# Interleaved high/low token layout, dispatch semaphores split in halves, and reordering of the prologue and of the hand-over from the shared expert to the routed experts

A Trainium2 kernel in raw Bass, reviewed for correctness before it was run.

## The reference

~~~python
import numpy as np
import jax
import jax.numpy as jnp
def _softmax(x, axis=-1):
    return jax.nn.softmax(x, axis=axis)
def _gelu(x):
    return jax.nn.gelu(x, approximate=True)
def _silu(x):
    return jax.nn.silu(x)
def _sigmoid(x):
    return jax.nn.sigmoid(x)
def _layernorm(x, axis=-1, eps=1e-05):
    m = jnp.mean(x, axis=axis, keepdims=True)
    v = jnp.var(x, axis=axis, keepdims=True)
    return (x - m) / jnp.sqrt(v + eps)
def _scatter_add(tgt, idx, src, axis=0):
    return tgt.at[idx].add(src)
def _segment_sum(src, seg, n):
    return jax.ops.segment_sum(src, seg, n)
kernel_name = 'mk_xattn_ffn_d1_seqx_r4_36979a'
def setup_inputs(seed: int=0):
    np.random.seed(seed)
    _w = jnp.asarray
    def _rec_inputs():
        import jax
        import jax.numpy as jnp
        _rk = jax.random.key(seed)
        x = -0.0003929 + 0.9999 * jax.random.normal(jax.random.fold_in(_rk, 1), (8, 256, 256), jnp.float32)
        _lenS = 256 - jax.random.randint(jax.random.fold_in(_rk, 7), (8,), 0, max(1, 256 // 4) + 1, jnp.int32)
        _lenS2 = 256 - jax.random.randint(jax.random.fold_in(_rk, 8), (8,), 0, max(1, 256 // 4) + 1, jnp.int32)
        _ctx_1024P = jax.random.normal(jax.random.fold_in(_rk, 11), (8, 16, 256), jnp.float32)
        _ctx_1024c = jax.random.dirichlet(jax.random.fold_in(_rk, 511), 0.3 * jnp.ones((16,), jnp.float32), (8, 256))
        _ctx_1024t = jnp.einsum('bsk,bkd->bsd', _ctx_1024c, _ctx_1024P)
        _ctx_1024t = _ctx_1024t * jax.lax.rsqrt(jnp.mean(jnp.square(_ctx_1024t)) + 1e-12) * 0.953939
        ctx_1024 = 2.81802e-05 + 1.00001 * (_ctx_1024t + 0.3 * jax.random.normal(jax.random.fold_in(_rk, 611), (8, 256, 256), jnp.float32))
        _validS = jnp.arange(256)[None, :] < _lenS[:, None]
        _validS2 = jnp.arange(256)[None, :] < _lenS2[:, None]
        _causal = jnp.tril(jnp.ones((256, 256), dtype=bool))
        mask_BxSxS2_ff1 = jnp.where(jnp.ones((8, 256, 256), dtype=bool), 1.0, 0.0).astype(jnp.float32)
        mask_BxS2_ff1 = jnp.where(jnp.ones((8, 256), dtype=bool), 1.0, 0.0).astype(jnp.float32)
        return (x, ctx_1024, mask_BxSxS2_ff1, mask_BxS2_ff1)
    x, ctx_1024, mask_BxSxS2_ff1, mask_BxS2_ff1 = _rec_inputs()
    def _L0_xattn_setup():
        import jax, jax.numpy as jnp
        import numpy as np
        key = jax.random.key(seed)
        ks = jax.random.split(key, 5)
        B, S, D = (8, 512, 256)
        return {'query': jax.random.normal(ks[0], (B, S, D), dtype=jnp.float32), 'key': jax.random.normal(ks[1], (B, S, D), dtype=jnp.float32), 'value': jax.random.normal(ks[2], (B, S, D), dtype=jnp.float32), 'cell_mask': jnp.ones((B, S, S), dtype=jnp.float32), 'seq_mask': jnp.ones((B, S), dtype=jnp.float32), 'W_k': jax.random.normal(ks[3], (D, D), dtype=jnp.float32) * (1.0 / np.sqrt(D)), 'b_k': jnp.zeros((D,), dtype=jnp.float32), 'W_o': jax.random.normal(ks[4], (D, D), dtype=jnp.float32) * (1.0 / np.sqrt(D)), 'b_o': jnp.zeros((D,), dtype=jnp.float32)}
    _L0_xattn_all = _L0_xattn_setup()
    _L0_xattn_in = {k: v for k, v in _L0_xattn_all.items() if k in ('W_k', 'b_k', 'W_o', 'b_o')}
    del _L0_xattn_all
    def _L0_ffn_setup():
        import jax, jax.numpy as jnp
        import numpy as np
        EPS = 1e-05
        LN_EPS = 1e-05
        NUM_EXPERTS = 8
        TOP_K = 2
        HIDDEN = 256
        INTER = 512
        def _swiglu(x, wg, wu, wd):
            return jax.nn.silu(x @ wg) * (x @ wu) @ wd
        key = jax.random.key(seed)
        ks = jax.random.split(key, 10)
        B, S, H, I, E = (8, 1024, HIDDEN, INTER, NUM_EXPERTS)
        std_h = 1.0 / np.sqrt(H)
        std_i = 1.0 / np.sqrt(I)
        return {'x': jax.random.normal(ks[0], (B, S, H), dtype=jnp.float32), 'ln_scale': jnp.ones((H,), dtype=jnp.float32), 'ln_bias': jnp.zeros((H,), dtype=jnp.float32), 'gate_w': jax.random.normal(ks[1], (E, H), dtype=jnp.float32) * 0.01, 'Wg': jax.random.normal(ks[2], (E, H, I), dtype=jnp.float32) * std_h, 'Wu': jax.random.normal(ks[3], (E, H, I), dtype=jnp.float32) * std_h, 'Wd': jax.random.normal(ks[4], (E, I, H), dtype=jnp.float32) * std_i, 'sWg': jax.random.normal(ks[5], (H, I), dtype=jnp.float32) * std_h, 'sWu': jax.random.normal(ks[6], (H, I), dtype=jnp.float32) * std_h, 'sWd': jax.random.normal(ks[7], (I, H), dtype=jnp.float32) * std_i}
    _L0_ffn_all = _L0_ffn_setup()
    _L0_ffn_in = {k: v for k, v in _L0_ffn_all.items() if k in ('ln_scale', 'ln_bias', 'gate_w', 'Wg', 'Wu', 'Wd', 'sWg', 'sWu', 'sWd')}
    del _L0_ffn_all
    return {'x': x, 'ctx_1024': ctx_1024, 'mask_BxSxS2_ff1': mask_BxSxS2_ff1, 'mask_BxS2_ff1': mask_BxS2_ff1, 'L0_xattn_W_k': _L0_xattn_in['W_k'], 'L0_xattn_b_k': _L0_xattn_in['b_k'], 'L0_xattn_W_o': _L0_xattn_in['W_o'], 'L0_xattn_b_o': _L0_xattn_in['b_o'], 'L0_ffn_ln_scale': _L0_ffn_in['ln_scale'], 'L0_ffn_ln_bias': _L0_ffn_in['ln_bias'], 'L0_ffn_gate_w': _L0_ffn_in['gate_w'], 'L0_ffn_Wg': _L0_ffn_in['Wg'], 'L0_ffn_Wu': _L0_ffn_in['Wu'], 'L0_ffn_Wd': _L0_ffn_in['Wd'], 'L0_ffn_sWg': _L0_ffn_in['sWg'], 'L0_ffn_sWu': _L0_ffn_in['sWu'], 'L0_ffn_sWd': _L0_ffn_in['sWd']}
def reference(x, ctx_1024, mask_BxSxS2_ff1, mask_BxS2_ff1, L0_xattn_W_k, L0_xattn_b_k, L0_xattn_W_o, L0_xattn_b_o, L0_ffn_ln_scale, L0_ffn_ln_bias, L0_ffn_gate_w, L0_ffn_Wg, L0_ffn_Wu, L0_ffn_Wd, L0_ffn_sWg, L0_ffn_sWu, L0_ffn_sWd):
    import jax
    import jax.numpy as jnp
    def _L0_xattn_ref(query, key, value, cell_mask, seq_mask, W_k, b_k, W_o, b_o):
        import jax, jax.numpy as jnp
        import numpy as np
        k_proj = jnp.einsum('bkd,qd->bkq', key, W_k) + b_k
        scores = jnp.einsum('bqd,bkd->bqk', query, k_proj)
        scores = scores + jnp.log(cell_mask) + jnp.log(seq_mask)[:, None, :]
        p_attn = jax.nn.softmax(scores, axis=-1)
        x = jnp.einsum('bqk,bkd->bqd', p_attn, value)
        return jnp.einsum('bqd,od->bqo', x, W_o) + b_o
    def _L0_ffn_ref(x, ln_scale, ln_bias, gate_w, Wg, Wu, Wd, sWg, sWu, sWd):
        import jax, jax.numpy as jnp
        import numpy as np
        EPS = 1e-05
        LN_EPS = 1e-05
        NUM_EXPERTS = 8
        TOP_K = 2
        HIDDEN = 256
        INTER = 512
        def _swiglu(x, wg, wu, wd):
            return jax.nn.silu(x @ wg) * (x @ wu) @ wd
        B, S, H = x.shape
        xf = x.reshape(-1, H)
        mu = jnp.mean(xf, axis=-1, keepdims=True)
        var = jnp.var(xf, axis=-1, keepdims=True)
        xn = (xf - mu) * jax.lax.rsqrt(var + LN_EPS) * ln_scale + ln_bias
        logits = xn @ gate_w.T
        probs = jax.nn.softmax(logits, axis=-1)
        tk_probs, tk_idx = jax.lax.top_k(probs, TOP_K)
        tk_probs = tk_probs / (jnp.sum(tk_probs, axis=-1, keepdims=True) + EPS)
        onehot = tk_idx[..., None] == jnp.arange(NUM_EXPERTS)[None, None, :]
        w = jnp.sum(tk_probs[..., None] * onehot.astype(tk_probs.dtype), axis=1)
        out = _swiglu(xf, sWg, sWu, sWd)
        for e in range(NUM_EXPERTS):
            out = out + w[:, e:e + 1] * _swiglu(xf, Wg[e], Wu[e], Wd[e])
        return out.reshape(B, S, H)
    x = x + _L0_xattn_ref(_layernorm(x, axis=-1), ctx_1024, ctx_1024, mask_BxSxS2_ff1, mask_BxS2_ff1, L0_xattn_W_k, L0_xattn_b_k, L0_xattn_W_o, L0_xattn_b_o)
    x = x + _L0_ffn_ref(_layernorm(x, axis=-1), L0_ffn_ln_scale, L0_ffn_ln_bias, L0_ffn_gate_w, L0_ffn_Wg, L0_ffn_Wu, L0_ffn_Wd, L0_ffn_sWg, L0_ffn_sWu, L0_ffn_sWd)
    return x
_drawn_inputs = setup_inputs
def setup_inputs(seed=0):
    import zlib
    import numpy as np
    out = dict(_drawn_inputs(seed))
    spreads = {'L0_xattn_b_k': (0.0, 0.1),
     'L0_xattn_b_o': (0.0, 0.1),
     'L0_ffn_ln_scale': (1.0, 0.2),
     'L0_ffn_ln_bias': (0.0, 0.1)}
    factors = {}
    for name, (base, spread) in spreads.items():
        noise = np.random.default_rng([zlib.crc32(name.encode()), seed]).standard_normal(out[name].shape)
        drawn = base * np.exp(spread * noise) if base else spread * noise
        out[name] = jnp.asarray(drawn.astype(out[name].dtype))
    for name, factor in factors.items():
        out[name] = (out[name] * factor).astype(out[name].dtype)
    return out
~~~

## The kernel before

This version passed the check below.

Parts that the change does not touch are left out, as marked.

~~~python
from contextlib import ExitStack
import concourse.bass as bass
from concourse import mybir
from concourse.alu_op_type import AluOpType as ALU
ACT = mybir.ActivationFunctionType
AX = mybir.AxisListType
F32 = mybir.dt.float32
F16 = mybir.dt.float16
BF16 = mybir.dt.bfloat16
I32 = mybir.dt.int32
U32 = mybir.dt.uint32
P = 128
B, S, D = 8, 256, 256
QT = S // P
DC = D // P
T = B * QT
N = B * S
E, TOP_K = 8, 2
I = 512
IC = I // P
CH = D * I // P
ET = N * TOP_K // P + E - 1
ROW = D + 2
LN_EPS = 1e-5
EPS = 1e-5
TINY = 2.0 ** -64
MASKED = -1e30
SX, SW, SG, SH = 2.0 ** 8, 2.0 ** 6, 2.0 ** 8, 4.0
CHUNKS_A = 8
FIRST_CHUNKS = 3
ROUTED = 7
PADS = -(-ET // B)
# ... lines 33 to 37 left out
def xattn_moe_kernel(nc, x, ctx_kd, ctx_dk, cell_mask, seq_mask, wk_t, wo_t, b_o, cols, experts, dispatch, out):
    with ExitStack() as stack:
        def sb(name, shape, dt=F32):
            return stack.enter_context(nc.sbuf_tensor(name, shape, dt))
        def sem(name):
            return stack.enter_context(nc.semaphore(name))
        bank = [stack.enter_context(nc.psum_tensor(f"bank{i}", [P, 512], F32)) for i in range(8)]
        w_parts = sb("w_parts", [P, 2, 3 * (E + 1) * CH], F16)
        w_hi, w_lo = w_parts[:, 0, :], w_parts[:, 1, :]
        stage = [sb(f"stage{i}", [P, CH])[:, :] for i in range(2)]
        wk = sb("wk", [P, DC, D])
        wo = sb("wo", [P, DC, D])
        bo = sb("bo", [P, D])
        col = sb("col", [P, DC, 3 + E])
        gate_bias = sb("gate_bias", [P, DC, 2 * E])
        gate_s = sb("gate_s", [P, DC, E])
        gate_hi = sb("gate_hi", [P, DC, E], F16)
        gate_lo = sb("gate_lo", [P, DC, E], F16)
        ident = sb("ident", [P, P])
        ones_b = sb("ones_b", [P, P], BF16)
        before = sb("before", [P, P], BF16)
        desc = sb("desc", [P, E, T])
        tile_no = sb("tile_no", [1, ET, E], BF16)
        tiny = sb("tiny", [P, 1])
        x1 = sb("x1", [P, T, D])
        rows = sb("rows", [P, T, ROW])
        xt_hi = sb("xt_hi", [P, T, DC, P], F16)
        xt_lo = sb("xt_lo", [P, T, DC, P], F16)
        mv3 = sb("mv3", [P, T, 2])
        work = sb("work", [P, 15 * 512])
        slot = [work[:, i * 512:(i + 1) * 512] for i in range(15)]
        def two(ap):
            return ap.rearrange("p (t d) -> p t d", t=2)
        x_in = [two(slot[0]), two(slot[1])]
        c_kd = [two(slot[2]), two(slot[3])]
        c_dk = [two(slot[4]), two(slot[5])]
        cm = [two(slot[6]), two(slot[7])]
# ... lines 75 to 80 left out
        ones = slot[13][:, 0:P]
        pad_row = rows[:, T - 1, :]
        stats = sb("stats", [P, 4, 6])
        stats3 = sb("stats3", [P, 2, 6])
# ... lines 85 to 108 left out
        small = sb("small", [P, 12, T])
        ve3, r03, r23, rs3, nm3, m1, mx, m2, z, e2, w1, w2 = [small[:, i, :] for i in range(12)]
        sg_c = sb("sg_c", [P, 2, E])
        n_e = sb("n_e", [P, 4, E])
        n_int = sb("n_int", [P, 2, E], I32)
        posf = sb("posf", [P, T])
        pos = [sb(f"pos{i}", [P, T], U32) for i in range(2)]
        te_cmp = slot[13][0:1, 0:ET * E].rearrange("p (i e) -> p i e", e=E)
        te_f = slot[13][0:1, 320:320 + 2 * ET].rearrange("p (a i) -> p a i", a=2)
        te = sb("te", [1, ET], I32)
        wk_in, wo_in, cols_in = sem("wk_in"), sem("wo_in"), sem("cols_in")
        x_loaded = [sem(f"x_loaded{i}") for i in range(2)]
        kd_loaded = [sem(f"kd_loaded{i}") for i in range(2)]
        dk_loaded = [sem(f"dk_loaded{i}") for i in range(2)]
        cm_loaded = [sem(f"cm_loaded{i}") for i in range(2)]
        sm_loaded = sem("sm_loaded")
        w_loaded = [sem(f"w_loaded{i}") for i in range(2)]
        late_loaded = [sem(f"late_loaded{i}") for i in range(4)]
        xg_loaded = [sem(f"xg_loaded{i}") for i in range(4)]
        pads_written = sem("pads_written")
        rows_sent = [sem(f"rows_sent{i}") for i in range(2)]
        shared_stored = [sem(f"shared_stored{i}") for i in range(2)]
        added = sem("added")
        consts_made = sem("consts_made")
        tri_zero = sem("tri_zero")
        gates_made = sem("gates_made")
        gb_summed, gb_copied = sem("gb_summed"), sem("gb_copied")
        xln_ready, tx_done, xt_ready = sem("xln_ready"), sem("tx_done"), sem("xt_ready")
        k_done, kt_ready, s_done = sem("k_done"), sem("kt_ready"), sem("s_done")
        xb_ready, logm_made, seqm_ready, pen_ready, logm_ready = (
# ... lines 139 to 172 left out
        def _(sp):
# ... lines 174 to 186 left out
            def load_seq(b):
                at_least(sp, seqm_ready, b)
                sp.dma_start(sm[:, :], seq_mask[bass.ds(b, 1), :].to_broadcast([P, S])).then_inc(sm_loaded, 16)
            def load_chunk(c, q):
                at_least(sp, wlo_ready, c - 1)
# ... lines 192 to 197 left out
            load_seq(0)
            sp.dma_start(col[:, :, :], cols).then_inc(cols_in, 16)
            sp.dma_start(bo[:, :], b_o.to_broadcast([P, D])).then_inc(cols_in, 16)
            load_x(1, 1)
            load_dk(1, 1)
# ... lines 203 to 208 left out
            sp.wait_ge(consts_made, 3)
            sp.dma_start(out_v[T], rows[:, T - 1, 0:D]).then_inc(pads_written, 16)
            def pad(b):
                sp.dma_start(disp_v[bass.ds(b * PADS, PADS)].rearrange("i p r -> p i r"),
# ... lines 213 to 234 left out
            loads(B - 1, 1)
            def store_shared(s, q):
                sp.wait_ge(y_ready, s + 1)
                sp.dma_start(ix(out_v, s), y[q]).then_inc(shared_stored[q], 16)
            c0 = FIRST_CHUNKS + CHUNKS_A
            def load_late(t, m):
                at_least(sp, wlo_ready, c0 + 4 * t + m - 3)
                sp.dma_start(stage[stages[m]], experts[bass.ds(c0 + 4 * t + m, 1)].rearrange("o p d -> (o p) d")
                             ).then_inc(late_loaded[m], 16)
            sp.wait_ge(xln_ready, B)
            sp.wait_ge(xb_ready, B)
            sp.wait_ge(a_done, B)
            for m in range(4):
                load_late(0, m)
            for s in range(ROUTED - 1):
                store_shared(s, s % 2)
            with sp.Fori(1, (T - 1 - ROUTED) // 2) as turn:
                t = sp.snap(turn)
                for k in range(2):
                    store_shared(2 * t + ROUTED - 3 + k, (ROUTED - 1 + k) % 2)
                    load_late(t, 2 * k)
                    load_late(t, 2 * k + 1)
            for s in range(T - 4, T - 2):
                store_shared(s, s % 2)
            def load_rows(i, q):
                at_least(sp, h_ready, i + T - 3)
                sp.dma_start(xg[q], ix(disp_v, i)).then_inc(xg_loaded[q], 16)
            for i in range(2):
                sp.wait_ge(rows_sent[i], 16 * T)
            load_rows(0, 0)
            load_rows(1, 1)
            for s in (T - 2, T - 1):
                store_shared(s, s % 2)
            load_rows(2, 2)
            load_rows(3, 3)
            with sp.Fori(0, (ET - 3 - 4) // 4) as turn:
                i = sp.snap(turn * 4 + 4)
                for q in range(4):
                    load_rows(i + q, q)
            for i in range(ET - 3, ET):
                load_rows(i, i % 4)
        @block.gpsimd
        def _(pool):
            pool.sem_inc(row_ready, 1)
            pool.memset(tiny[:, :], TINY).then_inc(consts_made, 1)
            pool.memset(pad_row, 0.0).then_inc(tri_zero, 1)
            pool.wait_ge(tri_zero, 1)
            pool.iota(rows[:, T - 1, D + 1:D + 2].bitcast(I32), pattern=[[1, 1]], base=N, channel_multiplier=1
                      ).then_inc(consts_made, 1)
            pool.memset(ident[:, :], 0.0).then_inc(tri_zero, 1)
            pool.wait_ge(tri_zero, 2)
            pool.affine_select(out=ident[:, :], in_=ident[:, :], compare_op=ALU.not_equal, fill=1.0, base=0,
                               pattern=[[-1, P]], channel_multiplier=1).then_inc(consts_made, 1)
            def residual(b, q):
                pool.wait_ge(x_loaded[q], 8 * (b - q) + 16)
                pool.tensor_tensor(x1[:, bass.ds(b * QT, QT), :], x_in[q],
                                   bo[:, :].rearrange("p (o d) -> p o d", o=1).to_broadcast([P, QT, D]), ALU.add
                                   ).then_inc(xb_ready, 1)
            def keep_row(c):
                pool.wait_ge(xf_ready, c + 1)
                pool.tensor_copy(rows[:, bass.ds(c * QT, QT), 0:D], xf).then_inc(row_ready, 1)
            def masks(b, q):
                pool.wait_ge(logm_made, b + 1)
                alone(pool, pool_passed)
                pool.tensor_scalar(cm[q], cm[q], 0.0, MASKED, ALU.is_le, ALU.mult).then_inc(pen_ready, 1)
                pool.wait_ge(seqm_ready, b + 1)
                pool.wait_ge(pen_ready, b + 1)
                pool.tensor_tensor(log_m[:, :, :], log_m[:, :, :], cm[q], ALU.add).then_inc(pen_added, 1)
                pool.wait_ge(pen_added, b + 1)
                pool.tensor_tensor(log_m[:, :, :], log_m[:, :, :],
                                   sm_log[:, :].rearrange("p (o k) -> p o k", o=1).to_broadcast([P, QT, S]), ALU.add
                                   ).then_inc(logm_ready, 1)
            pool.wait_ge(cols_in, 32)
            residual(0, 0)
            pool.memset(ones, 1.0).then_inc(consts_made, 1)
            pool.memset(ones_b[:, :], 1.0).then_inc(consts_made, 1)
            pool.memset(before[:, :], 1.0).then_inc(tri_zero, 1)
            pool.wait_ge(tri_zero, 3)
            pool.affine_select(out=before[:, :], in_=before[:, :], compare_op=ALU.is_gt, fill=0.0, base=0,
                               pattern=[[1, P]], channel_multiplier=-1).then_inc(consts_made, 1)
            residual(1, 1)
            masks(0, 0)
            pool.iota(desc[:, :, :], pattern=[[-1, E], [0, T]], base=E, channel_multiplier=0,
                      allow_small_or_imprecise_dtypes=True).then_inc(consts_made, 1)
            pool.iota(tile_no[:, :, :], pattern=[[1, ET], [0, E]], base=0, channel_multiplier=0,
                      allow_small_or_imprecise_dtypes=True).then_inc(consts_made, 1)
            residual(2, 0)
            masks(1, 1)
            with pool.Fori(0, (B - 2 - 2) // 2) as turn:
                b = pool.snap(turn * 2 + 2)
                residual(b + 1, 1)
                masks(b, 0)
                keep_row(b - 2)
                residual(b + 2, 0)
                masks(b + 1, 1)
                keep_row(b - 1)
            residual(B - 1, 1)
            masks(B - 2, 0)
            keep_row(B - 4)
            masks(B - 1, 1)
            keep_row(B - 3)
            keep_row(B - 2)
            pool.wait_ge(pads_written, 16 * (B + 1))
            pool.iota(rows[:, :, D + 1:D + 2].bitcast(I32), pattern=[[P, T], [1, 1]], base=0, channel_multiplier=1
                      ).then_inc(consts_made, 1)
            keep_row(B - 1)
            pool.wait_ge(consts_made, 9)
            pool.wait_ge(row_ready, B + 1)
            pool.wait_ge(pos_ready, 1)
            for k in range(TOP_K):
                pool.wait_ge(w_ready, k + 1)
                for t in range(T):
                    pool.indirect_dma_start(dispatch, bass.IndirectOffsetOnAxis(pos[k][:, t:t + 1], 0),
                                            rows[:, t, :], None).then_inc(rows_sent[k], 16)
            for i in range(2):
                pool.wait_ge(shared_stored[i], 16 * T // 2)
            def add_rows(i, q):
                pool.wait_ge(y_ready, i + T + 1)
                at_least(pool, added, 16 * i)
                alone(pool, pool_passed)
                pool.indirect_dma_start(out, bass.IndirectOffsetOnAxis(tok[:, q:q + 1], 0), y[q], None,
                                        compute_op=ALU.add).then_inc(added, 16)
            add_rows(0, 0)
# ... lines 358 to 365 left out
        def _(act):
            act.preload_act_table_set("natural_log_exp_and_others")
            def split_hi(c, q, loaded=None, count=None):
                act.wait_ge(loaded or w_loaded[q], count if loaded else 8 * (c - q) + 16)
                act.activation(w_hi[:, bass.ds(c * CH, CH)], stage[q], ACT.Copy, scale=SW
                               ).then_inc(whi_ready, 1)
            def rough_rstd(n, a, z_):
# ... lines 373 to 382 left out
            def k_out(b):
                act.wait_ge(k_done, b + 1)
                for m in range(DC):
                    e = act.activation(k_t[:, m, :], two(bank[1][:, :])[:, m, :], ACT.Identity, bias=col[:, m, 2:3])
                e.then_inc(kt_ready, 1)
            def x_out(b):
                act.wait_ge(tx_done, b + 1)
                act.activation(x_t, two(bank[0][:, :]), ACT.Copy).then_inc(xt_ready, 1)
            def p_out(c):
                act.wait_ge(tp_done, c + 1)
                act.activation(p_t, two(bank[3][:, :]), ACT.Copy).then_inc(pt_ready, 1)
            def a_out(c):
                act.wait_ge(a_done, c + 1)
                act.activation(a_t, two(bank[4][:, :]), ACT.Copy).then_inc(at_ready, 1)
            def xf_hi(c):
                act.wait_ge(txf_done, c + 1)
                act.activation(xt_hi[:, bass.ds(c * QT, QT), :, :],
                               bank[6][:, :].rearrange("p (t c q) -> p t c q", t=QT, c=DC), ACT.Copy, scale=SX
                               ).then_inc(xhi_ready, 1)
            def logs(b, q):
                act.wait_ge(cm_loaded[q], 8 * (b - q) + 16)
                at_least(act, s_masked, b)
                act.activation(log_m[:, :, :], cm[q], ACT.Ln, bias=tiny[:, :])
                at_least(act, logm_ready, b)
                act.wait_ge(sm_loaded, 16 * b + 16)
                act.activation(sm_log[:, :], sm[:, :], ACT.Ln, bias=tiny[:, :]).then_inc(logm_made, 1)
            act.wait_ge(consts_made, 3)
            rough_rstd(1, 2, 4)
            act.wait_ge(cols_in, 32)
            def step(b, q):
                reg = not isinstance(b, int)
                if reg or 3 <= b:
                    xf_hi(b - 3)
                if reg or b < B:
                    logs(b, q)
                if reg or 1 <= b <= B:
                    exps(b - 1, 1 - q)
                if reg or 1 <= b <= CHUNKS_A:
                    split_hi(b + FIRST_CHUNKS - 1, q)
                if not reg and b == B:
                    p_out(b - 1)
                if reg or b < B + 2:
                    rough_rstd(b + 2, 0 if reg or b >= 2 else 2, 4 if reg or b + 1 < B else 2)
                if reg or 1 <= b < B:
                    p_out(b - 1)
                if reg or b < B:
                    x_out(b)
                    k_out(b)
                if reg or 1 <= b <= B:
                    a_out(b - 1)
            step(0, 0)
            for c in range(FIRST_CHUNKS):
                split_hi(c, c % 2)
            step(1, 1)
            step(2, 0)
            with act.Fori(0, (B - 1 - 3) // 2) as turn:
                b = act.snap(turn * 2 + 3)
                step(b, 1)
                step(b + 1, 0)
            step(B - 1, (B - 1) % 2)
            step(B, B % 2)
            def silu(n, q):
                act.wait_ge(g_done, n + 1)
                at_least(act, h_ready, n)
                act.activation(g_act, bank[2 * q][:, :], ACT.Silu, scale=1.0 / (SX * SW)).then_inc(act_ready, 1)
            def h_out(n):
                act.wait_ge(th_done, n + 1)
                at_least(act, d_done, n)
                act.activation(h_hi, bank[4][:, :], ACT.Copy).then_inc(hhi_ready, 1)
            def xe_out(i, q):
                act.wait_ge(tg_done, i + 1)
                act.activation(xe_hi[q], bank[6][:, 0:D].rearrange("p (c t) -> p c t", c=DC), ACT.Copy, scale=SX
                               ).then_inc(ghi_ready, 1)
            def y_out(n, r):
                act.wait_ge(d_done, n + 1)
                at_least(act, added, 16 * (n - T - 3))
                act.activation(y[r], bank[5][:, 0:D], ACT.Copy, scale=1.0 / (SH * SW)
                               ).then_inc(y_ready, 1)
            act.preload_act_table(ACT.Silu)
# ... lines 462 to 472 left out
            act.preload_act_table(ACT.Silu)
            for s in range(2, ROUTED):
                h_out(s - 1)
                silu(s, s % 2)
                if s == ROUTED - 3:
                    act.preload_act_table_set("natural_log_exp_and_others")
                    act.wait_ge(d_ready, 1)
                    act.activation(expo, tmp, ACT.Exp).then_inc(expo_ready, 1)
                    act.preload_act_table(ACT.Silu)
            c0 = FIRST_CHUNKS + CHUNKS_A
            with act.Fori(0, (T - 1 - ROUTED) // 2) as turn:
                t = act.snap(turn)
                for k in range(2):
                    h_out(2 * t + ROUTED + k - 1)
                    silu(2 * t + ROUTED + k, (ROUTED + k) % 2)
                    for m in (2 * k, 2 * k + 1):
                        split_hi(c0 + 4 * t + m, stages[m], late_loaded[m], 16 * t + 16)
            h_out(T - 2)
            xe_out(0, 0)
            silu(T - 1, 1)
            def expert(i, k, more=True, y_too=True):
                h_out(i + T - 1)
                if more:
                    xe_out(i + 1, (k + 1) % 2)
                silu(i + T, k % 2)
                if y_too:
                    y_out(i + T - 1, (k + 3) % 4)
            expert(0, 0, y_too=False)
            act.wait_ge(shared_stored[0], 16 * T // 2)
# ... lines 502 to 513 left out
        def _(dve):
            def split_lo(c, q):
                dve.wait_ge(whi_ready, c + 1)
                dve.scalar_tensor_tensor(w_lo[:, bass.ds(c * CH, CH)], stage[q], SW,
# ... lines 518 to 601 left out
                alone(dve, dve_passed)
                for t in range(QT):
                    i = dve.bn_aggr(mv_xf[:, t, :], stats3[:, t, :])
                i.then_inc(mvx_ready, 1)
            def keep_means(c):
                dve.wait_ge(mvx_ready, c + 1)
                dve.tensor_copy(mv3[:, bass.ds(c * QT, QT), :], mv_xf[:, :, :]).then_inc(mv3_ready, 1)
            def xf_lo(c):
                dve.wait_ge(xhi_ready, c + 1)
                dve.scalar_tensor_tensor(xt_lo[:, bass.ds(c * QT, QT), :, :].rearrange("p t c q -> p (t c q)"),
                                         bank[6][:, :], SX,
                                         xt_hi[:, bass.ds(c * QT, QT), :, :].rearrange("p t c q -> p (t c q)"),
                                         ALU.mult, ALU.subtract).then_inc(xlo_ready, 1)
            norms(1, None, None, 0, 0)
            dve.wait_ge(cols_in, 32)
            for c in range(DC):
                dve.tensor_scalar(gate_bias[:, c, 0:E], col[:, c, 3:3 + E], col[:, c, 0:1], None, ALU.mult)
                i = dve.tensor_scalar(gate_bias[:, c, E:2 * E], col[:, c, 3:3 + E], col[:, c, 1:2], None, ALU.mult)
            i.then_inc(gates_made, 1)
            dve.wait_ge(gates_made, 1)
            dve.tensor_scalar(gate_hi[:, :, :], gate_bias[:, :, 0:E], SG, None, ALU.mult).then_inc(gates_made, 1)
            dve.wait_ge(gates_made, 2)
            dve.scalar_tensor_tensor(gate_lo[:, :, :], gate_bias[:, :, 0:E], SG, gate_hi[:, :, :],
                                     ALU.mult, ALU.subtract).then_inc(gates_made, 1)
            def step(b, q):
                reg = not isinstance(b, int)
                if reg or 1 <= b <= B:
                    add_mask(b - 1)
                if reg or 3 <= b:
                    xf_lo(b - 3)
                if reg or 1 <= b <= B:
                    max_of(b - 1)
                def before_means():
                    if reg or b < B:
                        seq_penalty(b)
                def before_roots():
                    if reg or b < B:
                        seq_penalty_added(b)
                    if reg or 3 <= b:
                        keep_means(b - 3)
                norms(b + 2, b - 2 if reg or b >= 2 else None, q, b + 1 if reg or b + 1 < B else None, 1 - q,
                      before_means, before_roots)
                if reg or 2 <= b:
                    xf_stats(b - 2)
                if reg or 1 <= b <= CHUNKS_A:
                    split_lo(b + FIRST_CHUNKS - 1, q)
                if reg or 2 <= b:
                    xf_means(b - 2)
            step(0, 0)
            for c in range(FIRST_CHUNKS):
                split_lo(c, c % 2)
            step(1, 1)
            dve.wait_ge(gb_summed, 1)
            dve.tensor_copy(sg_c[:, :, :], bank[7][:, P:P + 2 * E].rearrange("p (a e) -> p a e", a=2)
                            ).then_inc(gb_copied, 1)
            step(2, 0)
            with dve.Fori(0, (B - 1 - 3) // 2) as turn:
                b = dve.snap(turn * 2 + 3)
                step(b, 1)
                step(b + 1, 0)
            step(B - 1, (B - 1) % 2)
            step(B, B % 2)
            def h_mul(n, q, scalar, row=None):
                dve.wait_ge(u_done, n + 1)
                dve.wait_ge(act_ready, n + 1)
                at_least(dve, th_done, n)
                if row is not None:
                    dve.tensor_copy(tok[:, row:row + 1], xg[row][:, D + 1:D + 2].bitcast(U32))
                dve.scalar_tensor_tensor(h, bank[2 * q + 1][:, :], scalar, g_act, ALU.mult, ALU.mult
# ... lines 671 to 740 left out
            def positions():
                then(dve.tensor_tensor(offs, offs, over_tiles(n_e[:, 3, :]), ALU.add))
                then(dve.tensor_tensor(offs, offs, bank[7][:, 3 * P:4 * P].rearrange("p (e t) -> p e t", e=E), ALU.add))
                for k, one in enumerate((one1, one2)):
                    then(dve.tensor_tensor(tmp, offs, one, ALU.mult))
                    then(dve.tensor_reduce(posf[:, :], by_tile(tmp), AX.X, ALU.add))
                    i = dve.tensor_copy(pos[k][:, :], posf[:, :])
                    then(i)
            def weights_and_tiles():
# ... lines 750 to 757 left out
                then(dve.tensor_reduce(e2, by_tile(tmp), AX.X, ALU.add))
                then(dve.scalar_tensor_tensor(z, z, EPS, e2, ALU.mult, ALU.add))
                then(dve.tensor_scalar(z, z, 1.0, None, ALU.add))
                then(dve.reciprocal(w1, z))
                then(dve.tensor_tensor(w2, w1, e2, ALU.mult))
                dve.wait_ge(row_ready, B + 1)
                dve.tensor_scalar(rows[:, :, D], w1, SH / (SX * SW), None, ALU.mult).then_inc(w_ready, 1)
            shared_scale = SH / (SX * SW)
            c0 = FIRST_CHUNKS + CHUNKS_A
            def second_weights():
                dve.wait_ge(rows_sent[0], 16 * T)
                dve.tensor_scalar(rows[:, :, D], w2, SH / (SX * SW), None, ALU.mult).then_inc(w_ready, 1)
            def shared(s, q, meanwhile):
                h_low(s - 1)
                h_mul(s, q, shared_scale)
                meanwhile()
                y_shared(s - 1, 1 - q)
            def shared_and_split(first, count):
                with dve.Fori(0, count // 2) as turn:
                    t = dve.snap(turn + (first - ROUTED) // 2)
                    for k in range(2):
                        def split_two():
                            for m in (2 * k, 2 * k + 1):
                                split_lo(c0 + 4 * t + m, stages[m])
                        shared(2 * t + ROUTED + k, (first + k) % 2, split_two)
            h_mul(0, 0, shared_scale)
            xf_lo(B - 2)
            norms(B + 3, B - 1, (B - 1) % 2, None, None, lambda: keep_means(B - 2), lambda: h_low(0))
            xf_stats(B - 1)
            xf_means(B - 1)
            keep_means(B - 1)
            third_norm()
            h_mul(1, 1, shared_scale)
            y_shared(0, 0)
            xf_lo(B - 1)
            for s, part in enumerate((logits, choices, places, positions, weights_and_tiles), 2):
                shared(s, s % 2, part)
            shared_and_split(ROUTED, 4)
            second_weights()
            shared_and_split(ROUTED + 4, 4)
            h_low(T - 2)
            xe_low(0, 0)
            h_mul(T - 1, 1, shared_scale)
            y_shared(T - 2, 0)
            def expert(i, k, more=True):
                h_low(i + T - 1)
                if more:
                    xe_low(i + 1, (k + 1) % 2)
                at_least(dve, added, 16 * (i - 3))
                h_mul(i + T, k % 2, xg[k][:, D:D + 1], k)
            expert(0, 0)
            y_shared(T - 1, 1)
# ... lines 810 to 819 left out
        def _(pe):
            pe.wait_ge(consts_made, 3)
            def transposes(dst, src):
                for c in range(2):
                    for t in range(2):
                        i = pe.transpose(dst[:, c, t * P:(t + 1) * P], src[:, t, c * P:(c + 1) * P], ident[:, :])
                return i
            def products(dst, lhs, rhs):
                for m in range(2):
                    for c in range(2):
                        i = pe.matmul(dst[:, m, :], lhs[:, c, m * P:(m + 1) * P], rhs[:, c, :],
                                      start=(c == 0), stop=(c == 1))
                return i
            def xf_trans(c):
                pe.wait_ge(xf_ready, c + 1)
                for t in range(QT):
                    for m in range(DC):
                        i = pe.transpose(bank[6][:, (t * DC + m) * P:(t * DC + m + 1) * P],
                                         xf[:, t, m * P:(m + 1) * P], ident[:, :])
                i.then_inc(txf_done, 1)
            def gate_products(c):
                pe.wait_ge(xlo_ready, c + 1)
                for t in range(QT):
                    pair = [(xt_hi, gate_hi), (xt_hi, gate_lo), (xt_lo, gate_hi)]
                    for m in range(DC):
                        for j, (a, g) in enumerate(pair):
                            i = pe.matmul(bank[7][:, bass.ds((c * QT + t) * E, E)],
                                          a[:, bass.ds(c * QT + t, 1), m, :].rearrange("p o q -> p (o q)"),
                                          g[:, m, :], start=(m == 0 and j == 0), stop=(m == DC - 1 and j == 2))
                i.then_inc(lg_done, 1)
            def step(b, q):
                reg = not isinstance(b, int)
                s1, s2, s3, s4 = reg or b < B, reg or 1 <= b <= B, reg or 2 <= b <= B + 1, reg or 3 <= b
                if s4:
                    xf_trans(b - 3)
                if s3:
                    pe.wait_ge(at_ready, b - 1)
                    at_least(pe, x1_ready, b - 2)
# ... lines 858 to 898 left out
            step(B, B % 2)
            def three(dst, pairs, last):
                n = len(pairs)
                for j, (a_hi, a_lo, w) in enumerate(pairs):
                    for m, (a, part) in enumerate(((a_hi, 0), (a_hi, 1), (a_lo, 0))):
                        i = pe.matmul(dst, a, w[:, part, :], start=(j == 0 and m == 0), stop=(j == n - 1 and m == 2))
                i.then_inc(last, 1)
            def gate_up(n, q, xh, xl, w, between):
                at_least(pe, act_ready, n - 1)
                three(bank[2 * q][:, :], [(xh(c), xl(c), w[:, :, c * I:(c + 1) * I]) for c in range(DC)], g_done)
                between()
                at_least(pe, h_ready, n - 1)
                three(bank[2 * q + 1][:, :],
                      [(xh(c), xl(c), w[:, :, CH + c * I:CH + (c + 1) * I]) for c in range(DC)], u_done)
            def h_trans(n):
                pe.wait_ge(h_ready, n + 1)
                at_least(pe, hlo_ready, n)
                for j in range(IC):
                    i = pe.transpose(bank[4][:, j * P:(j + 1) * P], h[:, j * P:(j + 1) * P], ident[:, :])
                i.then_inc(th_done, 1)
            def rows_trans(i_, k):
                pe.wait_ge(xg_loaded[k], 4 * (i_ - k) + 16)
                at_least(pe, glo_ready, i_)
                for c in range(DC):
                    i = pe.transpose(bank[6][:, c * P:(c + 1) * P], xg[k][:, c * P:(c + 1) * P], ident[:, :])
                i.then_inc(tg_done, 1)
            def down(n, w):
                pe.wait_ge(hlo_ready, n + 1)
                at_least(pe, y_ready, n)
                three(bank[5][:, 0:D],
                      [(h_hi[:, j * P:(j + 1) * P], h_lo[:, j * P:(j + 1) * P],
                        w[:, :, 2 * CH + j * D:2 * CH + (j + 1) * D])
                       for j in range(IC)], d_done)
            w_shared = w_parts[:, :, 0:3 * CH]
            def shared(s, q, between):
                gate_up(s, q,
                        lambda c: xt_hi[:, bass.ds(s, 1), c, :].rearrange("p o q -> p (o q)"),
                        lambda c: xt_lo[:, bass.ds(s, 1), c, :].rearrange("p o q -> p (o q)"), w_shared, between)
            def count_rows():
                pe.wait_ge(both_ready, 1)
                pe.wait_ge(consts_made, 6)
                flat = both[:, :, :].rearrange("p e t -> p (e t)")
                pe.matmul(bank[7][:, 2 * P:3 * P], ones_b[:, :], flat, start=True, stop=True)
                pe.matmul(bank[7][:, 3 * P:4 * P], before[:, :], flat, start=True, stop=True).then_inc(cum_done, 1)
            def shared_and_down(s, q):
                shared(s, q, lambda: h_trans(s - 1))
                down(s - 1, w_shared)
            pe.wait_ge(wlo_ready, 3)
            shared(0, 0, lambda: None)
            step(B + 1, (B + 1) % 2)
            pe.wait_ge(x1_ready, B)
            shared_and_down(1, 1)
            xf_trans(B - 1)
            shared(2, 0, lambda: h_trans(1))
            gate_products(B - 1)
            down(1, w_shared)
            shared_and_down(3, 1)
            shared_and_down(4, 0)
            count_rows()
            for s in range(5, ROUTED):
                shared_and_down(s, s % 2)
            with pe.Fori(0, (T - 1 - ROUTED) // 2) as turn:
                s = pe.snap(turn * 2 + ROUTED)
                for k in range(2):
                    shared_and_down(s + k, (ROUTED + k) % 2)
            def last_between():
                h_trans(T - 2)
                rows_trans(0, 0)
            shared(T - 1, 1, last_between)
            down(T - 2, w_shared)
            pe.wait_ge(pos_ready, 1)
            pe.wait_ge(wlo_ready, 3 * (E + 1))
            def weights(i):
                off = pe.value_load(te[0:1, bass.ds(i, 1)], min_val=3 * CH, max_val=3 * E * CH)
                return w_parts[:, :, bass.ds(off, 3 * CH)]
            def expert_gate_up(i, k, w):
                pe.wait_ge(glo_ready, i + 1)
                def between():
                    h_trans(i + T - 1)
                    if not isinstance(i, int) or i + 1 < ET:
                        rows_trans(i + 1, (k + 1) % 4)
                gate_up(i + T, k % 2, lambda c: xe_hi[k % 2][:, c, :], lambda c: xe_lo[k % 2][:, c, :], w, between)
            def pairs(j, first, count, w_down, w_up):
                w_mid = None
                for k in range(count):
                    down(j + k + T - 1, w_down)
                    expert_gate_up(j + k + 1, (first + k + 1) % 4, w_up)
                    if k + 1 < count:
                        w_down = weights(j + k) if k == 0 else w_mid
                        w_mid, w_up = w_up, weights(j + k + 2)
                return w_up
# ... lines 990 to 998 left out
def kernel(**inputs):
# ... lines 1000 to 1026 left out
    args = [nc.dram_tensor(k, v.shape, _mybir.dt.from_np(v.dtype), kind="ExternalInput").ap()
            for k, v in arrays.items()]
    dispatch = nc.dram_tensor("dispatch", (B * PADS * P, ROW), _mybir.dt.float32, kind="Internal").ap()
    out = nc.dram_tensor("out_0_dram", (N + P, D), _mybir.dt.float32, kind="ExternalOutput").ap()
# ... lines 1031 to 1034 left out
~~~

## The change

The change stores the fp16 high and low parts of the tokens in one tensor `xt`, so that one dynamic slice per tile serves both parts. It splits the dispatch completion into four semaphores, so the second routing weight can be written for half of the tiles while the other half is still being sent. It moves the first mask and the third weight chunk to points where their inputs have arrived. At the hand-over it puts the last shared tile's activation and product ahead of the first routed tile's transpose, and lets SP issue the four first row loads together.

~~~diff
--- before.py
+++ after.py
@@ -60,10 +60,9 @@
         tile_no = sb("tile_no", [1, ET, E], BF16)
         tiny = sb("tiny", [P, 1])
         x1 = sb("x1", [P, T, D])
         rows = sb("rows", [P, T, ROW])
-        xt_hi = sb("xt_hi", [P, T, DC, P], F16)
-        xt_lo = sb("xt_lo", [P, T, DC, P], F16)
+        xt = sb("xt", [P, T, 2, DC, P], F16)
         mv3 = sb("mv3", [P, T, 2])
         work = sb("work", [P, 15 * 512])
         slot = [work[:, i * 512:(i + 1) * 512] for i in range(15)]
         def two(ap):
@@ -125,9 +124,9 @@
         w_loaded = [sem(f"w_loaded{i}") for i in range(2)]
         late_loaded = [sem(f"late_loaded{i}") for i in range(4)]
         xg_loaded = [sem(f"xg_loaded{i}") for i in range(4)]
         pads_written = sem("pads_written")
-        rows_sent = [sem(f"rows_sent{i}") for i in range(2)]
+        rows_sent = [sem(f"rows_sent{i}") for i in range(4)]
         shared_stored = [sem(f"shared_stored{i}") for i in range(2)]
         added = sem("added")
         consts_made = sem("consts_made")
         tri_zero = sem("tri_zero")
@@ -258,16 +257,14 @@
                 store_shared(s, s % 2)
             def load_rows(i, q):
                 at_least(sp, h_ready, i + T - 3)
                 sp.dma_start(xg[q], ix(disp_v, i)).then_inc(xg_loaded[q], 16)
-            for i in range(2):
-                sp.wait_ge(rows_sent[i], 16 * T)
-            load_rows(0, 0)
-            load_rows(1, 1)
-            for s in (T - 2, T - 1):
-                store_shared(s, s % 2)
-            load_rows(2, 2)
-            load_rows(3, 3)
+            store_shared(T - 2, (T - 2) % 2)
+            for i in range(4):
+                sp.wait_ge(rows_sent[i], 16 * T // 2)
+            for i in range(4):
+                load_rows(i, i)
+            store_shared(T - 1, (T - 1) % 2)
             with sp.Fori(0, (ET - 3 - 4) // 4) as turn:
                 i = sp.snap(turn * 4 + 4)
                 for q in range(4):
                     load_rows(i + q, q)
@@ -303,18 +300,18 @@
                 pool.wait_ge(pen_added, b + 1)
                 pool.tensor_tensor(log_m[:, :, :], log_m[:, :, :],
                                    sm_log[:, :].rearrange("p (o k) -> p o k", o=1).to_broadcast([P, QT, S]), ALU.add
                                    ).then_inc(logm_ready, 1)
-            pool.wait_ge(cols_in, 32)
-            residual(0, 0)
             pool.memset(ones, 1.0).then_inc(consts_made, 1)
             pool.memset(ones_b[:, :], 1.0).then_inc(consts_made, 1)
             pool.memset(before[:, :], 1.0).then_inc(tri_zero, 1)
             pool.wait_ge(tri_zero, 3)
             pool.affine_select(out=before[:, :], in_=before[:, :], compare_op=ALU.is_gt, fill=0.0, base=0,
                                pattern=[[1, P]], channel_multiplier=-1).then_inc(consts_made, 1)
+            masks(0, 0)
+            pool.wait_ge(cols_in, 32)
+            residual(0, 0)
             residual(1, 1)
-            masks(0, 0)
             pool.iota(desc[:, :, :], pattern=[[-1, E], [0, T]], base=E, channel_multiplier=0,
                       allow_small_or_imprecise_dtypes=True).then_inc(consts_made, 1)
             pool.iota(tile_no[:, :, :], pattern=[[1, ET], [0, E]], base=0, channel_multiplier=0,
                       allow_small_or_imprecise_dtypes=True).then_inc(consts_made, 1)
@@ -341,12 +338,13 @@
             pool.wait_ge(consts_made, 9)
             pool.wait_ge(row_ready, B + 1)
             pool.wait_ge(pos_ready, 1)
             for k in range(TOP_K):
-                pool.wait_ge(w_ready, k + 1)
-                for t in range(T):
-                    pool.indirect_dma_start(dispatch, bass.IndirectOffsetOnAxis(pos[k][:, t:t + 1], 0),
-                                            rows[:, t, :], None).then_inc(rows_sent[k], 16)
+                for half in range(2):
+                    pool.wait_ge(w_ready, 1 if k == 0 else 2 + half)
+                    for t in range(half * T // 2, (half + 1) * T // 2):
+                        pool.indirect_dma_start(dispatch, bass.IndirectOffsetOnAxis(pos[k][:, t:t + 1], 0),
+                                                rows[:, t, :], None).then_inc(rows_sent[2 * k + half], 16)
             for i in range(2):
                 pool.wait_ge(shared_stored[i], 16 * T // 2)
             def add_rows(i, q):
                 pool.wait_ge(y_ready, i + T + 1)
@@ -395,9 +393,9 @@
                 act.wait_ge(a_done, c + 1)
                 act.activation(a_t, two(bank[4][:, :]), ACT.Copy).then_inc(at_ready, 1)
             def xf_hi(c):
                 act.wait_ge(txf_done, c + 1)
-                act.activation(xt_hi[:, bass.ds(c * QT, QT), :, :],
+                act.activation(xt[:, bass.ds(c * QT, QT), 0, :, :],
                                bank[6][:, :].rearrange("p (t c q) -> p t c q", t=QT, c=DC), ACT.Copy, scale=SX
                                ).then_inc(xhi_ready, 1)
             def logs(b, q):
                 act.wait_ge(cm_loaded[q], 8 * (b - q) + 16)
@@ -416,8 +414,10 @@
                 if reg or b < B:
                     logs(b, q)
                 if reg or 1 <= b <= B:
                     exps(b - 1, 1 - q)
+                if not reg and b == 1:
+                    split_hi(2, 0)
                 if reg or 1 <= b <= CHUNKS_A:
                     split_hi(b + FIRST_CHUNKS - 1, q)
                 if not reg and b == B:
                     p_out(b - 1)
@@ -430,10 +430,10 @@
                     k_out(b)
                 if reg or 1 <= b <= B:
                     a_out(b - 1)
             step(0, 0)
-            for c in range(FIRST_CHUNKS):
-                split_hi(c, c % 2)
+            for c in range(2):
+                split_hi(c, c)
             step(1, 1)
             step(2, 0)
             with act.Fori(0, (B - 1 - 3) // 2) as turn:
                 b = act.snap(turn * 2 + 3)
@@ -487,10 +487,10 @@
                     silu(2 * t + ROUTED + k, (ROUTED + k) % 2)
                     for m in (2 * k, 2 * k + 1):
                         split_hi(c0 + 4 * t + m, stages[m], late_loaded[m], 16 * t + 16)
             h_out(T - 2)
+            silu(T - 1, 1)
             xe_out(0, 0)
-            silu(T - 1, 1)
             def expert(i, k, more=True, y_too=True):
                 h_out(i + T - 1)
                 if more:
                     xe_out(i + 1, (k + 1) % 2)
@@ -607,11 +607,11 @@
                 dve.wait_ge(mvx_ready, c + 1)
                 dve.tensor_copy(mv3[:, bass.ds(c * QT, QT), :], mv_xf[:, :, :]).then_inc(mv3_ready, 1)
             def xf_lo(c):
                 dve.wait_ge(xhi_ready, c + 1)
-                dve.scalar_tensor_tensor(xt_lo[:, bass.ds(c * QT, QT), :, :].rearrange("p t c q -> p (t c q)"),
-                                         bank[6][:, :], SX,
-                                         xt_hi[:, bass.ds(c * QT, QT), :, :].rearrange("p t c q -> p (t c q)"),
+                dve.scalar_tensor_tensor(xt[:, bass.ds(c * QT, QT), 1, :, :],
+                                         bank[6][:, :].rearrange("p (t c q) -> p t c q", t=QT, c=DC), SX,
+                                         xt[:, bass.ds(c * QT, QT), 0, :, :],
                                          ALU.mult, ALU.subtract).then_inc(xlo_ready, 1)
             norms(1, None, None, 0, 0)
             dve.wait_ge(cols_in, 32)
             for c in range(DC):
@@ -642,15 +642,17 @@
                 norms(b + 2, b - 2 if reg or b >= 2 else None, q, b + 1 if reg or b + 1 < B else None, 1 - q,
                       before_means, before_roots)
                 if reg or 2 <= b:
                     xf_stats(b - 2)
+                if not reg and b == 1:
+                    split_lo(2, 0)
                 if reg or 1 <= b <= CHUNKS_A:
                     split_lo(b + FIRST_CHUNKS - 1, q)
                 if reg or 2 <= b:
                     xf_means(b - 2)
             step(0, 0)
-            for c in range(FIRST_CHUNKS):
-                split_lo(c, c % 2)
+            for c in range(2):
+                split_lo(c, c)
             step(1, 1)
             dve.wait_ge(gb_summed, 1)
             dve.tensor_copy(sg_c[:, :, :], bank[7][:, P:P + 2 * E].rearrange("p (a e) -> p a e", a=2)
                             ).then_inc(gb_copied, 1)
@@ -763,11 +765,12 @@
                 dve.wait_ge(row_ready, B + 1)
                 dve.tensor_scalar(rows[:, :, D], w1, SH / (SX * SW), None, ALU.mult).then_inc(w_ready, 1)
             shared_scale = SH / (SX * SW)
             c0 = FIRST_CHUNKS + CHUNKS_A
-            def second_weights():
-                dve.wait_ge(rows_sent[0], 16 * T)
-                dve.tensor_scalar(rows[:, :, D], w2, SH / (SX * SW), None, ALU.mult).then_inc(w_ready, 1)
+            def second_weights(half):
+                dve.wait_ge(rows_sent[half], 16 * T // 2)
+                t = slice(half * T // 2, (half + 1) * T // 2)
+                dve.tensor_scalar(rows[:, t, D], w2[:, t], SH / (SX * SW), None, ALU.mult).then_inc(w_ready, 1)
             def shared(s, q, meanwhile):
                 h_low(s - 1)
                 h_mul(s, q, shared_scale)
                 meanwhile()
@@ -791,14 +794,16 @@
             y_shared(0, 0)
             xf_lo(B - 1)
             for s, part in enumerate((logits, choices, places, positions, weights_and_tiles), 2):
                 shared(s, s % 2, part)
-            shared_and_split(ROUTED, 4)
-            second_weights()
+            shared_and_split(ROUTED, 2)
+            second_weights(0)
+            shared_and_split(ROUTED + 2, 2)
+            second_weights(1)
             shared_and_split(ROUTED + 4, 4)
             h_low(T - 2)
+            h_mul(T - 1, 1, shared_scale)
             xe_low(0, 0)
-            h_mul(T - 1, 1, shared_scale)
             y_shared(T - 2, 0)
             def expert(i, k, more=True):
                 h_low(i + T - 1)
                 if more:
@@ -838,15 +843,15 @@
                                          xf[:, t, m * P:(m + 1) * P], ident[:, :])
                 i.then_inc(txf_done, 1)
             def gate_products(c):
                 pe.wait_ge(xlo_ready, c + 1)
+                tokens = xt[:, bass.ds(c * QT, QT)]
+                dst = bank[7][:, bass.ds(c * QT * E, QT * E)]
                 for t in range(QT):
-                    pair = [(xt_hi, gate_hi), (xt_hi, gate_lo), (xt_lo, gate_hi)]
                     for m in range(DC):
-                        for j, (a, g) in enumerate(pair):
-                            i = pe.matmul(bank[7][:, bass.ds((c * QT + t) * E, E)],
-                                          a[:, bass.ds(c * QT + t, 1), m, :].rearrange("p o q -> p (o q)"),
-                                          g[:, m, :], start=(m == 0 and j == 0), stop=(m == DC - 1 and j == 2))
+                        for j, (part, g) in enumerate(((0, gate_hi), (0, gate_lo), (1, gate_hi))):
+                            i = pe.matmul(dst[:, t * E:(t + 1) * E], tokens[:, t, part, m, :], g[:, m, :],
+                                          start=(m == 0 and j == 0), stop=(m == DC - 1 and j == 2))
                 i.then_inc(lg_done, 1)
             def step(b, q):
                 reg = not isinstance(b, int)
                 s1, s2, s3, s4 = reg or b < B, reg or 1 <= b <= B, reg or 2 <= b <= B + 1, reg or 3 <= b
@@ -930,11 +935,10 @@
                         w[:, :, 2 * CH + j * D:2 * CH + (j + 1) * D])
                        for j in range(IC)], d_done)
             w_shared = w_parts[:, :, 0:3 * CH]
             def shared(s, q, between):
-                gate_up(s, q,
-                        lambda c: xt_hi[:, bass.ds(s, 1), c, :].rearrange("p o q -> p (o q)"),
-                        lambda c: xt_lo[:, bass.ds(s, 1), c, :].rearrange("p o q -> p (o q)"), w_shared, between)
+                tokens = xt[:, bass.ds(s, 1)].rearrange("p o m c q -> p (o m) c q")
+                gate_up(s, q, lambda c: tokens[:, 0, c, :], lambda c: tokens[:, 1, c, :], w_shared, between)
             def count_rows():
                 pe.wait_ge(both_ready, 1)
                 pe.wait_ge(consts_made, 6)
                 flat = both[:, :, :].rearrange("p e t -> p (e t)")
@@ -960,12 +964,10 @@
             with pe.Fori(0, (T - 1 - ROUTED) // 2) as turn:
                 s = pe.snap(turn * 2 + ROUTED)
                 for k in range(2):
                     shared_and_down(s + k, (ROUTED + k) % 2)
-            def last_between():
-                h_trans(T - 2)
-                rows_trans(0, 0)
-            shared(T - 1, 1, last_between)
+            shared(T - 1, 1, lambda: h_trans(T - 2))
+            rows_trans(0, 0)
             down(T - 2, w_shared)
             pe.wait_ge(pos_ready, 1)
             pe.wait_ge(wlo_ready, 3 * (E + 1))
             def weights(i):
~~~

## The check

The check is the build for the chip, then a run in the instruction-level simulator with its race detector on. The run must end, and the outputs must be finite and agree with the reference within bounds. The ways it can end:

A. it passes
B. a data race: two accesses to the same memory (SBUF, PSUM or DRAM) that nothing orders, a PSUM bank conflict among them
C. a semaphore race: a wait that different increments can meet, or an increment or clear that is not ordered with a wait and can change what the wait sees
D. deadlock or hang: instructions wait on each other for ever, whether the build finds the cycle, the simulator stops, or the run times out
E. NaN or inf turns up in an output or on the way
F. wrong values: finite, but they differ from the reference by more than the check allows
G. a read of memory that was never written or still holds another tile's data, or an access out of bounds
H. the build refuses the kernel: no space, an operand or instruction that the hardware rules do not allow, or a check of the builder such as low-precision accumulation
I. the chip stops the program with an error

## The review, before the run

**Least trusted: the hand-over on SP.** The new SP order is `store_shared(T - 2, (T - 2) % 2)`, four waits on `rows_sent`, `load_rows(0..3)`, then `store_shared(T - 1, ...)`. With T = 16, `store_shared(14)` begins with `sp.wait_ge(y_ready, s + 1)`, so SP stops until `y_ready` is 15. Behind that wait sits `load_rows(0, 0)`, the only source of the first increment of `xg_loaded[0]`.

Who brings `y_ready` to 15:
- On DVE, `y_shared(0, 0)` gives 1.
- `shared(2..6)` gives `y_shared(1..5)`, for a total of 6.
- The three `shared_and_split` calls (2 + 2 + 4 tiles) give `y_shared(6..13)`, for a total of 14.
- The fifteenth is `y_shared(T - 2, 0)`. It follows `h_low(T - 2)`, `h_mul(T - 1, 1, shared_scale)` and `xe_low(0, 0)`.
- ACT's `y_out` increments only for routed tiles, which come later.

What stands in front of it:
- `y_shared(14)` needs PE's `down(T - 2, w_shared)`, which now stands after `rows_trans(0, 0)`.
- `rows_trans(0, 0)` opens with `pe.wait_ge(xg_loaded[k], 4 * (i_ - k) + 16)`, that is 16 on `xg_loaded[0]`.
- DVE's `xe_low(0, 0)` depends on ACT's `xe_out(0, 0)`, which waits `tg_done` ≥ 1 from the same transpose.

The circle is SP `store_shared(14)` → `y_ready` 15 → DVE `y_shared(14)` → PE `down(14)` → PE `rows_trans(0, 0)` → `xg_loaded[0]` 16 → SP `load_rows(0, 0)`, behind `store_shared(14)`. No other instruction increments `xg_loaded[0]`. Pool cannot help either: it waits for `shared_stored[0]` at 128 and sees 7 × 16 = 112. The old order issued `load_rows(0, 0)` and `load_rows(1, 1)` before `store_shared(T - 2)`, so the circle was open.

Moving `h_mul(T - 1)` and `silu(T - 1)` forward does not break it. They advance `h_ready` and `act_ready`, not `y_ready`.

**Dispatch halves.** Each `rows_sent[2 * k + half]` gets 8 × 16 = 128, and the waits ask for `16 * T // 2` = 128. `w_ready` reaches 1, 2, 3 and is awaited as 1, 2, 3. `second_weights(half)` overwrites column D only for tiles whose first send has completed. Safe.

**Split loops.** `shared_and_split(ROUTED, 2)`, `(ROUTED + 2, 2)` and `(ROUTED + 4, 4)` give t = 0, 1, 2 to 3, covering tiles 7 to 14 once. Every `first` is odd, so bank parity holds.

**Layout.** `xt` has the same bytes as the two old tensors. `xf_hi` writes part 0, `xf_lo` writes part 1, and both views are [P, 2, 2, 128] against bank 6. `(o m)` merges because o has size 1. `gate_products` keeps the same three products and one start flag per tile. Safe.

**Constants.** `consts_made` is still incremented on Pool in the same sequence: 4 `ones`, 5 `ones_b`, 6 `before`. The waits for 3, 6 and 9 keep their meaning.

**Masks before the residual.** `masks(0, 0)` needs `logm_made` and `seqm_ready` from step 0 of ACT and DVE. In the visible code, the norm of x(0) comes before step 0, and step 0 handles the norm of x(1); neither needs `xb_ready`. This looks sound.

**Third chunk.** `split_hi(2, 0)` and `split_lo(2, 0)` move together and still precede chunk 3, so the `whi_ready` and `wlo_ready` order holds. SP's chunk 4 load now waits until the middle of step 1. Whether the loads that step 1 needs are issued before it lies in lines not shown. That is a second, lesser place where a wait could close on itself.

**Numerics.** Nothing in the arithmetic changes.

The first stop to expect is at the hand-over: SP on `y_ready`, PE on `xg_loaded[0]`, ACT on `tg_done`, and DVE in `xe_low(0, 0)`.

Chances: A 4%, B 2%, C 1%, D 90%, E 0.5%, F 0.5%, G 0.5%, H 1%, I 0.5%.

Forecast: D

## The result

The version deadlocked.

~~~text
DeadlockException: Deadlock detected!
simulate(): machine quiescent with 11 timeline(s) still parked — deadlock:
  core 0 I-1066: parked on SemWait { wait: SyncWait { sync_type: semaphore, id: 195, ant_name: Some("tg_done"), wait_mode: sem_ge_imm, wait_value: Some(1), wait_reg: None }, receive_overhead_ns: 8 }
  core 0 I-1068: parked on DeviceAcquire { device: Engine { engine: Activation, component: WAIT_STAGE }, role: OTHER, parts: DeviceParts { mask: 65535, mode: 0 } }
  core 0 I-2141: parked on SemWait { wait: SyncWait { sync_type: semaphore, id: 196, ant_name: Some("ghi_ready"), wait_mode: sem_ge_imm, wait_value: Some(1), wait_reg: None }, receive_overhead_ns: 7 }
  core 0 I-2143: parked on DeviceAcquire { device: Engine { engine: DVE, component: WAIT_STAGE }, role: OTHER, parts: DeviceParts { mask: 65535, mode: 0 } }
  core 0 I-289: parked on SemWait { wait: SyncWait { sync_type: semaphore, id: 194, ant_name: Some("y_ready"), wait_mode: sem_ge_imm, wait_value: Some(15), wait_reg: None }, receive_overhead_ns: 0 }
  core 0 I-3158: parked on DeviceAcquire { device: Engine { engine: PE, component: WAIT_STAGE }, role: OTHER, parts: DeviceParts { mask: 65535, mode: 0 } }
  core 0 I-3158: parked on SemWait { wait: SyncWait { sync_type: semaphore, id: 118, ant_name: Some("xg_loaded0"), wait_mode: sem_ge_imm, wait_value: Some(16), wait_reg: None }, receive_overhead_ns: 29 }
  core 0 I-3159: parked on DeviceAcquire { device: Engine { engine: PE, component: WAIT_STAGE }, role: OTHER, parts: DeviceParts { mask: 65535, mode: 0 } }
  core 0 I-3161: parked on DeviceAcquire { device: Engine { engine: PE, component: WAIT_STAGE }, role: OTHER, parts: DeviceParts { mask: 65535, mode: 0 } }
  core 0 I-615: parked on SemWait { wait: SyncWait { sync_type: semaphore, id: 127, ant_name: Some("shared_stored0"), wait_mode: sem_ge_imm, wait_value: Some(128), wait_reg: None }, receive_overhead_ns: 8 }
  Core 0: ACT waits for PE, PE waits for SP, SP waits for ACT.
  The program has branches, so an instruction said to be still to come may never run.
  Core 0: ACT is stuck at I-1066 (Activation, kernel.py:454): tg_done (Sem195) is 0 and must be >= 1. PE I-3159 (Matmult, kernel.py:928) would add 1, but comes 1 instruction after I-3158, where PE is stuck; 6 more instructions would add to it.
  Core 0: PE is stuck at I-3158 (Matmult, kernel.py:928): xg_loaded0 (Sem118) is 0 and must be >= 16. SP I-295 (DMACopy, kernel.py:260) would add 16, but comes 3 instructions after I-289, where SP is stuck; 2 more instructions would add to it.
[cut]
~~~

## The repair

A later version passed the same check. Against the failing version:

~~~diff
--- before.py
+++ after.py
@@ -252,24 +252,24 @@
                 for k in range(2):
                     store_shared(2 * t + ROUTED - 3 + k, (ROUTED - 1 + k) % 2)
                     load_late(t, 2 * k)
                     load_late(t, 2 * k + 1)
             for s in range(T - 4, T - 2):
                 store_shared(s, s % 2)
             def load_rows(i, q):
                 at_least(sp, h_ready, i + T - 3)
                 sp.dma_start(xg[q], ix(disp_v, i)).then_inc(xg_loaded[q], 16)
-            store_shared(T - 2, (T - 2) % 2)
             for i in range(4):
                 sp.wait_ge(rows_sent[i], 16 * T // 2)
             for i in range(4):
                 load_rows(i, i)
-            store_shared(T - 1, (T - 1) % 2)
+            for s in (T - 2, T - 1):
+                store_shared(s, s % 2)
             with sp.Fori(0, (ET - 3 - 4) // 4) as turn:
                 i = sp.snap(turn * 4 + 4)
                 for q in range(4):
                     load_rows(i + q, q)
             for i in range(ET - 3, ET):
                 load_rows(i, i % 4)
         @block.gpsimd
         def _(pool):
             pool.sem_inc(row_ready, 1)
~~~

## Which parts matter

Each of these was run through the same check:

- only the part of the repair at lines 261 to 261 (from `store_shared(T - 2, (T - 2) % 2)`) of the failing version: deadlocked, as before
- only the part of the repair at lines 266 to 266 (from `store_shared(T - 1, (T - 1) % 2)`) of the failing version: deadlocked, as before

## Why

**The fault is on SP, in the order of the hand-over.** The failing version issues `store_shared(T - 2, (T - 2) % 2)`, then the four `rows_sent` waits, then `load_rows(i, i)` for the four buffers. With T = 16 the store opens with `sp.wait_ge(y_ready, s + 1)`, a wait for 15. The tool finds SP at I-289 on `y_ready` >= 15, and places I-295, the load that would raise `xg_loaded0`, behind it.

Each engine has its waiter ahead of what another engine needs:

- **SP:** `store_shared(14)` is parked; `load_rows(0, 0)` comes after it.
- **PE:** `rows_trans(0, 0)` is parked (I-3158) on `xg_loaded0` >= 16; `down(T - 2, w_shared)` comes after it. I-3159, which would raise `tg_done`, comes one instruction later.
- **ACT:** `xe_out(0, 0)` is parked (I-1066) on `tg_done` >= 1; its increment of `ghi_ready` comes after that wait.
- **DVE:** I-2141 is parked on `ghi_ready` >= 1, which fits `xe_low(0, 0)`; `y_shared(T - 2, 0)` comes after it.

The count for `y_ready` follows from the calls. `y_shared(0, 0)` gives one, the five `shared` calls for s = 2 to 6 give five, and the three `shared_and_split` calls give 2 + 2 + 4. That is 14. The fifteenth is `y_shared(14)`. It stands behind DVE's parked instruction, and it also depends on PE's `down(14)`. So SP waits for DVE, DVE for ACT, ACT for PE, and PE for SP.

The tool's short circle says "SP waits for ACT". ACT's `y_out` also raises `y_ready`, but its routed calls lie behind I-1066. Both routes end at the same ACT wait.

Pool's wait on `shared_stored0` >= 128 is a consequence. The even stores before tile 14 give 7 × 16 = 112.

**What closed the circle.** The earlier version already had `rows_trans(0, 0)` ahead of `down(14)`, inside `last_between`. It also had `xe_low(0, 0)` ahead of `y_shared(14)`. It passed because SP issued `load_rows(0, 0)` and `load_rows(1, 1)` before either late store. Moving the store of tile 14 in front of the loads is the one edge that was missing.

**The repair** moves that store behind all four loads, next to the store of tile 15. The first load then needs the dispatch and an early `h_ready`, and nothing that hangs on the first row. The fourth load asks for `h_ready` 16. By the order shown that comes from `h_mul(15)`, which stands before `xe_low(0, 0)`. This removes the cycle, so it is a cure.

The two part runs show that the move needs both ends:

- With only line 261 removed, tile 14 is never stored. By count, `shared_stored[0]` stops at 112 while Pool and ACT ask for 128. That run deadlocked, though its parked list is not shown.
- With only line 266 changed, the early store remains, and so does the original circle. That run deadlocked too.

They are therefore two halves of one fault and not two faults. The rest of the change is kept unaltered in the version that passed: the `xt` layout, the four `rows_sent` semaphores, the halved second weights, the moved mask and third chunk, and the reordered `silu`, `h_mul` and `rows_trans`. None of it causes the deadlock.

**Not settled.** The report is cut before it prints the value of `y_ready`. The bodies of `y_shared` and `xe_low` are left out, so their waits are read from call order and the parked list. Opening the circle instead on PE and DVE, by putting `down(14)` and `y_shared(14)` ahead of the first routed transpose and split, is not run.

## On a chip

The same order would hang a chip, since each engine runs its own instruction stream and the four waits satisfy one another only in a circle. The Trainium skill, "Debugging Trainium Hangs", names unsatisfiable semaphore waits as a cause of kernel hangs, and such a run ends in the runtime's execution timeout. No run on a chip is shown.

## The review in hindsight

The review was right, and its deciding step was to ask what lies behind SP's new first wait: "Behind that wait sits `load_rows(0, 0)`, the only source of the first increment of `xg_loaded[0]`." Counting `y_shared` calls to 14 and following the fifteenth through DVE and PE closed the circle. The forecast stops, SP on `y_ready`, PE on `xg_loaded[0]`, ACT on `tg_done` and DVE in `xe_low(0, 0)`, agree with the parked list, as does the wait for 128 on Pool; the 112 is a count from the code, and the part of the report shown does not print it.

Two statements are loose. "`down(T - 2, w_shared)`, which now stands after `rows_trans(0, 0)`" suggests a new order, yet `last_between` already put the transpose ahead of `down(14)`. Only SP's order was new in the circle.

"No other instruction increments `xg_loaded[0]`" is too strong. The loop and tail loads into buffer 0 do so as well, and the tool counts "2 more instructions". They stand later on SP, so the conclusion holds.

## What to carry to other kernels

When a store is moved ahead of a load on one in-order queue, write down what the store waits for and follow it through every engine until it reaches data already in memory or comes back to that queue. Check the order of the other engines even where the change leaves it alone: here transpose before down-projection on PE, and split before output on DVE, were harmless until SP's order changed. A repair that moves an instruction has two ends, and removing it at one place without adding it at the other starves the semaphore it feeds.
